# A change to a kernel

A Trainium2 kernel in raw Bass. Each change is traced through the code before it is run; then its result is given, and at the end why.

## The inputs

From the reference program:

~~~python
kernel_name = 'mk_sandwich_d1_jaxref_r4_25b3a3'
~~~

The reference program's inputs, by name, type and shape:

~~~text
L0_attn_x: float32 [16, 512, 256]
L0_attn_proj_local: float32 [256, 256]
L0_attn_proj_global: float32 [256, 256]
L0_attn_Wl_in: float32 [768, 256]
L0_attn_bl_in: float32 [768]
L0_attn_Wl_out: float32 [256, 256]
L0_attn_bl_out: float32 [256]
L0_attn_Wg_in: float32 [768, 256]
L0_attn_bg_in: float32 [768]
L0_attn_Wg_out: float32 [256, 256]
L0_attn_bg_out: float32 [256]
L0_attn_fusion_w: float32 [2]
L0_attn_ln_gamma: float32 [256]
L0_attn_ln_beta: float32 [256]
L0_ffn_w_router: float32 [256, 32]
L0_ffn_w_gate: float32 [32, 256, 256]
L0_ffn_w_up: float32 [32, 256, 256]
L0_ffn_w_down: float32 [32, 256, 256]
~~~

## The kernel

This version passes the check below. Parts that the changes do not touch are left out, as marked.

~~~python
import concourse.bass as bass
from concourse import mybir
from contextlib import ExitStack
E_PARTS_Q = (0, 0, 0, 1, 1, 2)
E_PARTS_K = (0, 1, 2, 0, 1, 0)
def attention_moe_program(nc, T, x, pT_l, pT_g, winT_l, winT_g, woT_l, woT_g, bqk_l, bqk_g, bv_l, bv_g,
                          bo_l, bo_g, fusion_w, gamma, beta, w_router, w_gate, w_up, w_down, out):
    f32, bf16, u32 = mybir.dt.float32, mybir.dt.bfloat16, mybir.dt.uint32
    ALU, ACT, AX = mybir.AluOpType, mybir.ActivationFunctionType, mybir.AxisListType
    P = 128
    D = 256
    NH, HD = 16, 16
    WIN = 256
    NW = T // WIN
    E = 32
# ... lines 16 to 19 left out
    UNITS = 24
    LU = 8
    GROUPS = 8
    NPART = 6 * HD
    KROWS = NPART + 3
    BROW = KROWS + 1
    CHUNKS = [(r, min(P, CAP - r)) for r in range(0, CAP, P)]
    NCH = len(CHUNKS)
    ROW = D + 4
    MEAN, RSTD, GATE, TOKEN = D, D + 1, D + 2, D + 3
    PIECES = [p_ for p_ in ((0, CAP // P, P), (CAP // P, 1, CAP % P)) if p_[1] * p_[2]]
# ... lines 31 to 33 left out
    def nth(w, per, k=0):
        i, c = w
        n = c * per + k + 1
        return n if i is None else i * (2 * per) + n
    def back(w, n=1):
        return (w[0], w[1] - n)
    def exists(w):
        return w[0] is not None or 0 <= w[1] < NW
    def num(w):
        return w[1] if w[0] is None else w[0] * 2 + w[1]
    def wait(eng, sem, w, per=1, k=0):
        if exists(w):
            eng.wait_ge(sem, nth(w, per, k))
    x_w = x.rearrange("b s f -> (b s) f").rearrange("(w q p) f -> w p q f", q=2, p=P)
# ... lines 48 to 50 left out
    with ExitStack() as ctx:
        def sb(name, shape, dt=f32, on=ctx):
            return on.enter_context(nc.sbuf_tensor(name, shape, dt))
        def sem(name):
            return ctx.enter_context(nc.semaphore(name))
# ... lines 56 to 59 left out
        onesb = sb("onesb", [P, P], bf16)
        iota_e = sb("iota_e", [P, E])
        mhalf = sb("mhalf", [P, 4])
        weff = sb("weff", [P, 2, 2, 3 * D])
        wo = sb("wo", [P, 4, D])
        bqk = sb("bqk", [P, 2, 4])
        bias_row = sb("bias_row", [P, D])
# ... lines 67 to 72 stand in the diff
        ve_e = sb("ve_e", [P, 2, NCH])
        rs_e = sb("rs_e", [P, 2, NCH])
        v_pad = sb("v_pad", [P, 2, 2, 2, NH, 32])
        xw = sb("xw", [P, 2, 2, D])
        xr = sb("xr", [P, 2, 2, D])
        xn = sb("xn", [P, 2, D])
        xnT = sb("xnT", [P, 2, WIN])
# ... lines 80 to 82 left out
        mx = sb("mx", [P, 2, 2, NH])
        mneg = sb("mneg", [P, 2, 2, NH])
        mparts = sb("mparts", [P, 2, 2, 3, NH], bf16)
        mT = sb("mT", [48, 2, WIN], bf16)
        OT = sb("OT", [P, 2, 4, WIN])
        rden = sb("rden", [P, 2, NH])
        On = sb("On", [P, 2, 2, D])
        OnT = sb("OnT", [P, 2, 2, WIN])
        fbuf = sb("fbuf", [P, 2, D])
        ybuf = sb("ybuf", [P, 2, D])
        xrow = sb("xrow", [P, 2, ROW])
        x1 = xrow[:, :, 0:D]
        left = sb("left", [P, 2])
        obuf = sb("obuf", [P, 2, D])
        xn2 = sb("xn2", [P, 2, D])
        xn2T = sb("xn2T", [P, 2, WIN])
# ... lines 99 to 110 left out
        base = sb("base", [P, E])
# ... lines 112 to 119 left out
        with ExitStack() as prep:
            pT = sb("pT", [P, 2, 2, D], on=prep)
            winT = sb("winT", [P, 2, 2, 3 * D], on=prep)
            bv = sb("bv", [P, 4], on=prep)
            bvb = sb("bvb", [P, 4, P], on=prep)
            bo = sb("bo", [P, 2, D], on=prep)
            fus = sb("fus", [P, 2], on=prep)
            fus_e = sb("fus_e", [P, 2], on=prep)
            fus_m = sb("fus_m", [P, 2], on=prep)
        with ExitStack() as attn:
            pt = sb("pt", [P, 8, 512], on=attn)
            stack = sb("stack", [P, 2, 2, 2, 8, 2, WIN], bf16, on=attn)
        with ExitStack() as experts:
            erows = sb("erows", [P, RING, NCH, ROW], on=experts)
            zb = sb("zb", [P, RING, NCH, D], on=experts)
            idx_e = sb("idx_e", [P, RING, NCH], u32, on=experts)
            eT = sb("eT", [P, 2, 2, CAP], on=experts)
            sg = sb("sg", [P, 2, CAP], on=experts)
# ... lines 138 to 145 stand in the diff
        fus_exp = sem("fus_exp")
        wo_ready = sem("wo_ready")
        bias_ps = sem("bias_ps")
        const_pool = sem("const_pool")
        const_dve = sem("const_dve")
        zeroed = sem("zeroed")
        x_in = [sem("x_in0"), sem("x_in1")]
# ... lines 153 to 166 left out
        v_ready = sem("v_ready")
        s1_full = sem("s1_full")
        s1_read = sem("s1_read")
# ... lines 170 to 215 left out
        oe_ready = sem("oe_ready")
        oe_out = [sem(f"oe_out{n}") for n in range(RING)]
        TR_USES = [("x2T", 3, x2T_ready, 1, 0), ("lg", 3, lg_ready, 1, 0), ("n_g0", 2, on_ready[1], 2, 0),
                   ("n_g1", 2, on_ready[1], 2, 1), ("mT_g", 1, mT_ready[1], 1, 0), ("oT_g", 2, onT_ready[1], 1, 0),
                   ("cs", 3, cs_read, 1, 0), ("op", 2, f_ready, 1, 0), ("n_l0", 1, on_ready[0], 2, 0),
                   ("n_l1", 1, on_ready[0], 2, 1), ("mT_l", 0, mT_ready[0], 1, 0), ("oT_l", 1, onT_ready[0], 1, 0)]
        PJ_USES = [("xnT", 0, xnT_ready, 1, 0), ("p0", 0, x32_ready, 4, 0), ("p1", 0, x32_ready, 4, 1),
                   ("p2", 0, x32_ready, 4, 2), ("p3", 0, x32_ready, 4, 3), ("v0", 0, v_ready, 2, 0),
                   ("v1", 0, v_ready, 2, 1)]
        AT = {"xnT": 0, "x2T": 0, "split_g": 0, "p0": 1, "lg": 1, "p1": 2, "top": 2, "p2": 3, "n_g0": 3, "p3": 4,
              "n_g1": 4, "norm0": 4, "v0": 5, "mT_g": 5, "gate": 5, "v1": 6, "oT_g": 6, "cs": 7, "op": 8, "split_l": 10,
              "f1": 10, "n_l0": 11, "n_l1": 12, "stats_y": 12, "mT_l": 13, "oT_l": 14, "z": 14, "stats_x1": 17, "xn2": 20,
# ... lines 228 to 234 stand in the diff
            eng.wait_ge(const_pool, 1)
            eng.wait_ge(sem, value)
        def wait_read(eng, uses, name, s, ago):
            at = [u[0] for u in uses].index(name)
            step, left = s, ago
            while left:
                at -= 1
                if at < 0:
                    at, step = len(uses) - 1, back(step)
                    if step[0] is None and step[1] < 0:
                        return
# ... lines 246 to 253 stand in the diff
            with eng.Fori(0, (NW - 6) // 2) as i:
                one((i, 4), 0)
                one((i, 5), 1)
            for s in range(NW - 2, NW + 3):
                one((None, s), s % 2)
        def expert_turns(eng, one, tail=0):
            turns = (E - RING) // RING
# ... lines 261 to 267 left out
        def eexists(e):
            return e[0] is not None or 0 <= e[1] < E
        def eth(e, per=1, k=0):
            i, n = e
            n = n * per + k + 1
            return n if i is None else i * (RING * per) + n
        def ering(e, size, per):
            i, n = e
            n = per * (n // size + 1)
            return n if i is None else i * (RING // size * per) + n
        def enum(e):
            return e[1] if e[0] is None else e[0] * RING + e[1]
        def alternate(w, per):
            i, n = w
            n = per * (n // 2 + 1)
            return n if i is None else i * per + n
        def stages(s):
            return [w if exists(w) else None for w in (s, back(s, 1), back(s, 2), back(s, 3))]
        def q_stack(par, b, h, lo, n, rows=KROWS):
            return stack[0:rows, par, b, 0, h % 8, h // 8, lo:lo + n]
        def k_stack(par, b, h, lo, n, rows=KROWS):
            return stack[0:rows, par, b, 1, h % 8, h // 8, lo:lo + n]
# ... lines 290 to 311 stand in the diff
            def expert_weights(e):
                r, before = e[1] % 3, (e[0], e[1] - 3)
                if eexists(before):
                    wait_alone(sp, gu_full, eth(before, 2, 1))
                for n in range(3):
                    if n == 2 and eexists(before):
                        wait_alone(sp, ye_full, eth(before))
                    sp.dma_start(ew[:, r, n, :, :], w_e[n][bass.ds(enum(e), 1)].rearrange("e p c f -> (e p) c f")
                                 ).then_inc((gu_in, gu_in, down_in)[n][r], 16)
            w_e = [w.rearrange("e (c p) f -> e p c f", p=P) for w in (w_gate, w_up, w_down)]
            def spread_parts(j, a, par):
                b, qk = j // 2, j % 2
                wait_alone(sp, lo_ready, nth(a, 4, j))
                for n, part in enumerate((E_PARTS_Q, E_PARTS_K)[qk]):
                    sp.dma_start(stack[HD * n:HD * n + HD, par, b, qk, :, :, :].rearrange("d h t n -> d h (t n)"),
                                 parts[:, j, part, :]).then_inc(spread[j], 16)
            def maxima_in(b, w, par):
                wait_alone(sp, mT_ready[b], nth(w, 1))
                sp.dma_start(stack[NPART:KROWS, par, b, 0, :, :, :].rearrange("r h t n -> r (h t) n"), mT[:, b, :]
                             ).then_inc(m_in[b], 16)
            def step(s, par):
                a, c, d, f = stages(s)
                ahead = back(s, -2)
                if a and (ahead[0] is not None or ahead[1] < NW):
                    wait_alone(sp, xn_ready, nth(a, 1))
                    sp.dma_start(xw[:, par, :, :], x_w[bass.ds(num(ahead), 1)].rearrange("w p q f -> (w p) q f")
                                 ).then_inc(x_in[par], 16)
                if a:
                    if exists(back(a, 2)):
                        wait_alone(sp, s2_full, nth(back(a, 2), UNITS, UNITS - 1))
# ... lines 342 to 348 left out
                if d:
                    if exists(back(d, 2)):
                        wait_alone(sp, x1_ready, nth(back(d, 2), 1))
                    sp.dma_start(xr[:, par, :, :], x_w[bass.ds(num(d), 1)].rearrange("w p q f -> (w p) q f")
                                 ).then_inc(xr_in[par], 16)
                if f:
                    wait_alone(sp, o_ready, nth(f, 1))
                    sp.dma_start(out_w[bass.ds(num(f), 1)].rearrange("w p q f -> (w p) q f"), obuf[:, :, :]).then_inc(o_out, 16)
                if a:
                    maxima_in(0, a, par)
                if s[0] is None and s[1] < 3:
                    for n in range(s[1], ZDMAS, 3):
                        zero_slots(n)
                if s[0] is None and s[1] == NW - 2:
                    for e in range(3):
                        expert_weights((None, e))
            steps(sp, step)
            sp.wait_ge(pv_full, GROUPS * NW)
            sp.wait_ge(scat, 32 * NW)
            rows_e = slots_d.rearrange("(e r) f -> e r f", e=E)
            def expert(e):
                r, before = e[1] % RING, (e[0], e[1] - RING)
                if eexists(before):
                    wait_alone(sp, oe_ready, eth(before))
                for n, (lo, m) in enumerate(CHUNKS):
                    sp.dma_start(erows[0:m, r, n, :], rows_e[bass.ds(enum(e), 1), lo:lo + m, :].rearrange("e r f -> (e r) f")
                                 ).then_inc(er_in[r], 16)
                if e[0] is not None or e[1] >= 3:
                    expert_weights(e)
            expert_turns(sp, expert)
            sp.wait_ge(o_out, 16 * NW)
            for r in range(RING):
                sp.wait_ge(oe_out[r], 16 * NCH * len(range(r, E, RING)))
        @block.gpsimd
        def _(pool):
# ... lines 384 to 389 left out
            pool.iota(left[:, :], pattern=[[-P, 2]], base=T, channel_multiplier=-1, allow_small_or_imprecise_dtypes=True)
            pool.iota(iota_e[:, :], pattern=[[1, E]], base=0, channel_multiplier=0, allow_small_or_imprecise_dtypes=True)
            pool.drain()
            for m in (ident, identb):
                pool.affine_select(out=m[:, :], in_=m[:, :], compare_op=ALU.not_equal, fill=1.0,
                                   base=0, pattern=[[-1, P]], channel_multiplier=1)
            pool.affine_select(out=tri[:, :], in_=tri[:, :], compare_op=ALU.is_gt, fill=0.0,
# ... lines 397 to 402 stand in the diff
                pool.tensor_tensor(rstd[:, n, :], ve[:, n, :], mhalf[:, 0:2], ALU.pow).then_inc(ln_rstd[n], 1)
            def remainder(j, a):
                wait(pool, hi_ready, a, 4, j)
                if j < 2:
                    wait(pool, mid_ready, back(a), 4, j + 2)
                else:
# ... lines 409 to 415 left out
            def step(s, par):
                a, c, d, f = stages(s)
                nxt = back(s, -1)
                if a:
                    for j in range(4):
                        remainder(j, a)
                        if j == 3 and (nxt[0] is not None or nxt[1] < NW):
# ... lines 423 to 433 left out
                if d:
                    inv_std(1, d)
                    wait(pool, n1_ready, d)
                    pool.tensor_tensor(ybuf[:, :, :], fbuf[:, :, :], gamma_row[:, :].unsqueeze(1).to_broadcast([P, 2, D]), ALU.mult)
                    pool.drain()
                    pool.tensor_tensor(ybuf[:, :, :], ybuf[:, :, :], beta_row[:, :].unsqueeze(1).to_broadcast([P, 2, D]), ALU.add
# ... lines 440 to 444 left out
                    wait(pool, xn2_ready, back(d))
                    pool.wait_ge(xr_in[par], xr_count(d))
                    pool.tensor_tensor(x1[:, :, :], ybuf[:, :, :], xr[:, par, :, :], ALU.add).then_inc(x1_ready, 1)
                    inv_std(3, d)
                    inv_std(4, d)
            def xr_count(d):
# ... lines 451 to 463 stand in the diff
            def expert(e):
                last, old = back(e), back(e, 2)
                if eexists(old):
                    r = old[1] % RING
                    pool.wait_ge(ne_ready, eth(old))
                    for lo, n, m in PIECES:
                        done = pool.tensor_tensor(zb[0:m, r, lo:lo + n, :], zb[0:m, r, lo:lo + n, :],
                                                  erows[0:m, r, lo:lo + n, 0:D], ALU.add)
                    done.then_inc(oe_ready, 1)
                    wait_alone(pool, oe_ready, eth(old))
                    for n, (lo, m) in enumerate(CHUNKS):
                        pool.indirect_dma_start(
                            out=out_t, out_offset=bass.IndirectOffsetOnAxis(ap=idx_e[0:m, r, n:n + 1], axis=0),
                            in_=zb[0:m, r, n, :], in_offset=None, bounds_check=T - 1, oob_is_err=False).then_inc(oe_out[r], 16)
                if eexists(last):
                    pool.wait_ge(ve_ready, eth(last))
                    pool.tensor_tensor(rs_e[:, last[1] % 2, :], ve_e[:, last[1] % 2, :], mhalf[:, 0:NCH], ALU.pow
                                       ).then_inc(rs_ready, 1)
# ... lines 482 to 487 stand in the diff
            for b in range(2):
                for c in range(2):
                    act.wait_ge(w_fold, n + 1)
                    act.activation(weff[:, b, c, 0:512].rearrange("p (x d h) -> p x d h", d=HD, h=8),
                                   banks[2 * (n // 2 % 2)][:, :].rearrange("p (x h d) -> p x d h", d=HD, h=8), ACT.Copy)
                    act.wait_ge(w_fold, n + 2)
                    act.activation(weff[:, b, c, 512:768], banks[2 * (n // 2 % 2) + 1][:, 0:256], ACT.Copy).then_inc(w_fold_out, 1)
                    n += 2
            def exps(u, c):
                wait(act, s2_full, c, UNITS, u)
                if u < 8:
                    wait(act, pv_full, back(c), GROUPS, 6 + u // 4)
                elif u < 16:
# ... lines 501 to 503 left out
                act.activation(pt[:, u % 8, :], S2[u % 2][:, :], ACT.Exp).then_inc(p_ready, 1)
            def values_out(g, c):
                wait(act, pv_full, c, GROUPS, g)
                b = g // 4
                wait(act, nrm_full[b], back(c), 2, 1)
                act.activation(OT[:, b, g % 4, :], PV[:, 0:WIN], ACT.Copy).then_inc(ot_ready, 1)
            def projected(j, a, par):
# ... lines 511 to 517 stand in the diff
                last.then_inc(x32_ready, 1)
            def v_out(q, a, par):
# ... lines 520 to 526 stand in the diff
                if exists(back(a)):
                    act.wait_ge(m_in[b], nth(back(a), 16, 15))
                act.activation(mT[:, b, :], TR[0:48, 0:WIN // 2].bitcast(bf16), ACT.Copy).then_inc(mT_ready[b], 1)
            def onT_out(b, w):
                wait(act, onT_full[b], w)
                wait(act, o_full, back(w))
                act.activation(OnT[:, b, :, :].rearrange("p t n -> p (t n)"), TR[:, :], ACT.Copy).then_inc(onT_ready[b], 1)
            def step(s, par):
                a, c, d, f = stages(s)
                for k in range(UNITS):
                    if c:
                        exps(k, c)
                        if k in GROUP_AT:
                            values_out(GROUP_AT[k], c)
                    if d and k == LAST_GROUP_AT:
                        values_out(GROUPS - 1, d)
# ... lines 543 to 549 stand in the diff
                        act.activation(xn2T[:, :, :].rearrange("p c n -> p (c n)"), TR[:, :], ACT.Copy).then_inc(x2T_ready, 1)
                    for j in range(4):
                        if a and k == AT[f"p{j}"]:
                            projected(j, a, par)
                    if c and k == AT["mT_g"]:
                        maxima_out(1, c)
                    for q in range(2):
                        if a and k == AT[f"v{q}"]:
                            v_out(q, a, par)
                    if d and k == AT["oT_g"]:
                        onT_out(1, d)
                    if f and k == AT["gate"]:
# ... lines 562 to 571 left out
            def transposed(e):
                act.wait_ge(eT_full, eth(e))
                for c in range(2):
                    last = act.activation(eT[:, e[1] % 2, c, :], banks[c][:, 0:CAP], ACT.Copy)
                last.then_inc(eT_ready, 1)
            def expert(e):
                for m in range(2):
# ... lines 579 to 581 left out
                    act.activation(sg[:, m, :], banks[2 + 2 * m][:, 0:CAP], ACT.Silu).then_inc(sg_ready, 1)
# ... lines 583 to 587 left out
        def _(dve):
            dve.memset(zeros[:, :], 0.0)
            dve.memset(base[:, :], 0.0)
            dve.memset(mv_e[:, :, :, :], 0.0)
            dve.memset(v_pad[:, :, :, :, :, :], 0.0)
            dve.drain()
            for p_ in range(2):
                for q in range(2):
# ... lines 596 to 602 stand in the diff
            dve.drain()
            dve.tensor_scalar(fus_m[:, 0:1], fus_m[:, 1:2], -1.0, None, ALU.mult).then_inc(fus_sem, 1)
            dve.wait_ge(fus_exp, 1)
            dve.reduce_sum(fus_m[:, 1:2], fus_e[:, :], AX.X)
            dve.drain()
            dve.reciprocal(fus_m[:, 1:2], fus_m[:, 1:2])
            dve.drain()
            dve.tensor_scalar(fus_e[:, :], fus_e[:, :], fus_m[:, 1:2], None, ALU.mult)
            dve.drain()
            for b in range(2):
                dve.tensor_scalar(wo[:, 2 * b:2 * b + 2, :], wo[:, 2 * b:2 * b + 2, :], fus_e[:, b:b + 1], None, ALU.mult)
                dve.tensor_scalar(bo[:, b, :], bo[:, b, :], fus_e[:, b:b + 1], None, ALU.mult)
            dve.drain()
            dve.tensor_tensor(bias_row[:, :], bo[:, 0, :], bo[:, 1, :], ALU.add).then_inc(wo_ready, 1)
# ... lines 617 to 626 stand in the diff
                    dve.bn_stats(bst[:, n, q, :], src[:, q, :])
                dve.drain()
                for q in range(2):
                    dve.bn_aggr(mv[:, n, q, :], bst[:, n, q, :])
                dve.drain()
                dve.tensor_scalar(ve[:, n, :], mv[:, n, :, 1], EPS, None, ALU.add).then_inc(ln_var[n], 1)
            def norm(n, dst, src, sem, w):
                wait(dve, ln_rstd[n], w)
                for q in range(2):
                    last = dve.tensor_scalar(dst[:, q, :], src[:, q, :], mv[:, n, q, 0:1], rstd[:, n, q:q + 1],
                                             ALU.subtract, ALU.mult)
                last.then_inc(sem, 1)
            def first_stats(w, par):
                dve.wait_ge(x_in[par], alternate(w, 16))
                stats(0, xw[:, par, :, :], w)
            def first_norm(w, par):
                wait(dve, xnT_full, back(w))
                norm(0, xn, xw[:, par, :, :], xn_ready, w)
            def high_part(j, a):
                wait(dve, x32_ready, a, 4, j)
                if exists(back(a)):
                    dve.wait_ge(spread[j], nth(back(a), 96, 95))
                dve.tensor_copy(parts[:, j, 0, :], x32[:, j % 2, :]).then_inc(hi_ready, 1)
            def mid_part(j, a):
                wait(dve, rest_ready, a, 4, j)
                dve.tensor_copy(parts[:, j, 1, :], rest[:, j % 2, :]).then_inc(mid_ready, 1)
            def maximum(u, a):
# ... lines 654 to 664 stand in the diff
                wait(dve, mT_full[b], back(a))
                dve.tensor_scalar(mparts[:, b, :, 0, :], mx[:, b, :, :], -1.0, None, ALU.mult)
                dve.drain()
                dve.scalar_tensor_tensor(mneg[:, b, :, :], mx[:, b, :, :], -1.0, mparts[:, b, :, 0, :], ALU.mult, ALU.subtract)
                dve.drain()
                dve.tensor_copy(mparts[:, b, :, 1, :], mneg[:, b, :, :])
                dve.drain()
                dve.tensor_tensor(mparts[:, b, :, 2, :], mneg[:, b, :, :], mparts[:, b, :, 1, :], ALU.subtract
                                  ).then_inc(mparts_ready[b], 1)
            def normalise(b, q, w):
                wait(dve, nrm_full[b], w, 2, q)
                src = TR[:, :].rearrange("p (h m) -> p h m", m=32)
                dve.reciprocal(rden[:, b, :], src[:, :, HD])
                dve.drain()
                wait(dve, onT_full[b], back(w))
                dve.tensor_tensor(On[:, b, q, :].rearrange("p (h d) -> p h d", d=HD), src[:, :, 0:HD],
                                  rden[:, b, :].unsqueeze(2).to_broadcast([P, NH, HD]), ALU.mult).then_inc(on_ready[b], 1)
            def route_top(d):
                wait(dve, lg_full, d)
                wait(dve, gsum_ready, back(d))
                dve.tensor_copy(lg[:, :, :], TR[:, 0:2 * E].rearrange("p (q e) -> p q e", q=2))
                dve.drain()
                for q in range(2):
                    dve.max(top[:, q, :], lg[:, q, :])
                dve.drain()
# ... lines 690 to 692 left out
                dve.drain()
                dve.tensor_copy(idx_f[:, :], top_i[:, :, 0])
                dve.drain()
# ... lines 696 to 699 left out
            def route_slot(d):
                wait(dve, cs_full, d)
                dve.tensor_tensor(pos[:, :, :], TR[:, 0:2 * E].rearrange("p (q e) -> p q e", q=2),
                                  base[:, :].unsqueeze(1).to_broadcast([P, 2, E]), ALU.add)
                wait(dve, gsum_ready, d)
                dve.reciprocal(gate1[:, :], gsum[:, :])
                dve.drain()
                dve.tensor_tensor(base[:, :], TR[:, 2 * E:3 * E], base[:, :], ALU.add).then_inc(cs_read, 1)
                dve.tensor_tensor(posh[:, :, :], pos[:, :, :], hot[:, :, :], ALU.mult)
                dve.drain()
                dve.reduce_sum(pos1[:, :], posh[:, :, :], AX.X)
                dve.drain()
                dve.tensor_scalar(okf[:, :], pos1[:, :], float(CAP), None, ALU.is_lt)
                dve.scalar_tensor_tensor(slotf[:, :], idx_f[:, :], float(CAP), pos1[:, :], ALU.mult, ALU.add)
                dve.drain()
# ... lines 715 to 717 left out
                dve.drain()
# ... lines 719 to 721 left out
                dve.tensor_scalar(left[:, :], left[:, :], -float(WIN), None, ALU.add)
            def step(s, par):
                a, c, d, f = stages(s)
                nxt = back(s, -1)
                first = a and (nxt[0] is not None or nxt[1] < NW)
                for k in range(UNITS):
# ... lines 728 to 745 left out
                    if first and k == AT["norm0"]:
                        first_stats(nxt, 1 - par)
                    if first and k == AT["norm0"] + 1:
                        first_norm(nxt, 1 - par)
                    if f and k == AT["cs"]:
                        route_slot(f)
                    if a and k == AT["split_l"]:
                        split_maxima(0, a)
                    if a:
                        for u in S1_AT.get(k, ()):
                            maximum(u, a)
                    if d and k == AT["op"]:
                        wait(dve, o_full, d)
                        wait(dve, y_ready, back(d))
                        dve.tensor_tensor(fbuf[:, :, :], TR[:, :].rearrange("p (q f) -> p q f", q=2),
                                          bias_row[:, :].unsqueeze(1).to_broadcast([P, 2, D]), ALU.add).then_inc(f_ready, 1)
                        dve.drain()
# ... lines 763 to 778 left out
                    if d and k == AT["stats_xn2"]:
                        dve.drain()
# ... lines 781 to 784 left out
            def norms(e):
# ... lines 786 to 789 left out
                for lo, n, m in PIECES:
                    dve.tensor_scalar(idx_e[0:m, r, lo:lo + n], erows[0:m, r, lo:lo + n, TOKEN], -1.0, float(T), ALU.mult, ALU.add)
                for n, (lo, m) in enumerate(CHUNKS):
                    last = dve.tensor_scalar(zb[0:m, r, n, :], erows[0:m, r, n, 0:D], erows[0:m, r, n, MEAN:MEAN + 1],
                                             erows[0:m, r, n, RSTD:RSTD + 1], ALU.subtract, ALU.mult)
                last.then_inc(xe_ready, 1)
            def expert(e):
# ... lines 797 to 799 left out
                if eexists(old):
                    r, b = old[1] % RING, old[1] % 2
                    dve.wait_ge(rs_ready, eth(old))
                    for n, (lo, m) in enumerate(CHUNKS):
# ... lines 804 to 806 left out
                if eexists(e):
                    for m in range(2):
                        dve.wait_ge(sg_ready, eth(e, 2, m))
                        dve.tensor_tensor(hT[:, e[1] % 2, m, :], banks[3 + 2 * m][:, 0:CAP], sg[:, m, :], ALU.mult).then_inc(h_ready, 1)
                if eexists(last):
                    r, b = last[1] % RING, last[1] % 2
                    dve.wait_ge(ye_full, eth(last))
                    for n, (lo, m) in enumerate(CHUNKS):
                        done = dve.scalar_tensor_tensor(zb[0:m, r, n, :], banks[6 + n // 2][0:m, n % 2 * D:(n % 2 + 1) * D],
                                                        erows[0:m, r, n, GATE:GATE + 1], zb[0:m, r, n, :], ALU.mult, ALU.add)
                    done.then_inc(ze_ready, 1)
                    dve.drain()
                    for n, (lo, m) in enumerate(CHUNKS):
                        dve.bn_stats(bst_e[0:m, n, :], zb[0:m, r, n, :])
                    dve.drain()
                    for n, (lo, m) in enumerate(CHUNKS):
                        dve.bn_aggr(mv_e[0:m, b, n, :], bst_e[0:m, n, :])
                    dve.drain()
                    dve.tensor_scalar(ve_e[:, b, :], mv_e[:, b, :, 1], EPS, None, ALU.add).then_inc(ve_ready, 1)
            norms((None, 0))
# ... lines 827 to 833 stand in the diff
                    if n >= 4:
                        pe.wait_ge(w_fold_out, n // 2 - 1)
                    for half, (lo, width) in enumerate(((0, 512), (512, 256))):
                        for kc in range(2):
                            last = pe.matmul(banks[2 * (n // 2 % 2) + half][:, 0:width], pT[:, b, kc, c * P:(c + 1) * P],
                                             winT[:, b, kc, lo:lo + width], start=(kc == 0), stop=(kc == 1))
                        last.then_inc(w_fold, 1)
                    n += 2
            pe.wait_ge(wo_ready, 1)
# ... lines 843 to 849 stand in the diff
                if u == 0:
                    for j in (0, 1):
                        pe.wait_ge(spread[j], nth(c, 96, 95))
                    pe.wait_ge(m_in[0], nth(c, 16, 15))
                if u == LU:
                    for j in (2, 3):
                        pe.wait_ge(spread[j], nth(c, 96, 95))
                    pe.wait_ge(m_in[1], nth(c, 16, 15))
                if u >= 2:
                    wait(pe, p_ready, c, UNITS, u - 2)
                else:
                    wait(pe, p_ready, back(c), UNITS, UNITS - 2 + u)
                bank = S2[u % 2]
                if u < LU:
                    pe.matmul(bank[:, :], identb[:, :], tri[:, :].unsqueeze(1).to_broadcast([P, 4, P]), start=True, stop=False)
                    for h2 in range(2):
                        for j in range(2):
                            h = 2 * u + h2
                            last = pe.matmul(bank[:, (2 * h2 + j) * P:(2 * h2 + j + 1) * P], k_stack(par, 0, h, j * P, P),
                                             q_stack(par, 0, h, j * P, P), start=False, stop=(h2 == 1 and j == 1))
                else:
                    diagonal = bank[:, :].rearrange("p (a n) -> p a n", n=P)[:, 0:4:3, :]
                    pe.matmul(diagonal, identb[:, :], tri[:, :].unsqueeze(1).to_broadcast([P, 2, P]), start=True, stop=False)
                    for kb in range(2):
                        for qb in range(2):
                            last = pe.matmul(bank[:, (2 * kb + qb) * P:(2 * kb + qb + 1) * P],
                                             k_stack(par, 1, u - LU, kb * P, P, BROW), q_stack(par, 1, u - LU, qb * P, P, BROW),
                                             start=False, stop=(kb == 1 and qb == 1))
                last.then_inc(s2_full, 1)
            def values(g, c, par):
                wait(pe, ot_ready, c if g else back(c), GROUPS, (g - 1) % GROUPS)
                if g < 4:
                    wait(pe, p_ready, c, UNITS, 2 * g + 1)
                    for j in range(2):
                        for h4 in range(4):
                            last = pe.matmul(PV[32 * h4:32 * h4 + 32, j * P:(j + 1) * P], v_pad[:, par, j, 0, 4 * g + h4, :],
                                             pt[:, (2 * g + h4 // 2) % 8, (2 * (h4 % 2) + j) * P:(2 * (h4 % 2) + j + 1) * P],
                                             start=True, stop=True)
                else:
                    u0 = LU + 4 * (g - 4)
                    wait(pe, p_ready, c, UNITS, u0 + 3)
                    for kb in range(2):
                        for h4 in range(4):
                            last = pe.matmul(PV[32 * h4:32 * h4 + 32, 0:WIN], v_pad[:, par, kb, 1, 4 * (g - 4) + h4, :],
# ... lines 894 to 901 stand in the diff
                                         xnT[:, c, :], start=(c == 0), stop=(c == 1))
                last.then_inc(pj_full, 1)
# ... lines 904 to 910 stand in the diff
                if u == 0:
                    for j in (0, 1):
                        pe.wait_ge(spread[j], nth(a, 96, 95))
# ... lines 914 to 924 stand in the diff
                            last = pe.matmul(bank[:, (2 * n + j) * P:(2 * n + j + 1) * P], q_stack(par, 0, 2 * u + n, j * P, P, NPART),
                                             k_stack(par, 0, 2 * u + n, j * P, P, NPART), start=True, stop=True)
                        elif j == 0:
                            last = pe.matmul(bank[:, n * WIN:(n + 1) * WIN], q_stack(par, 1, u - LU, n * P, P, NPART),
                                             k_stack(par, 1, u - LU, 0, WIN, NPART), start=True, stop=True)
                last.then_inc(s1_full, 1)
            def four_transposes(src, sem_full):
                for n in range(4):
                    last = pe.transpose(TR[:, n * P:(n + 1) * P], src(n), ident[:, :])
                last.then_inc(sem_full, 1)
            def maxima_T(b, a, s):
                pe.wait_ge(const_pool, 1)
                wait_read(pe, TR_USES, ("mT_l", "mT_g")[b], s, 1)
                wait_alone(pe, mparts_ready[b], nth(a, 1))
                trb = TR[:, :].bitcast(bf16)
# ... lines 940 to 943 left out
                wait_read(pe, TR_USES, f"n_{'lg'[b]}{q}", s, 1)
                wait(pe, ot_ready, w, GROUPS, 3 + 4 * b)
                four_transposes(lambda n: OT[:, b, n, q * P:(q + 1) * P], nrm_full[b])
            def out_T(b, w, s):
                wait_read(pe, TR_USES, f"oT_{'lg'[b]}", s, 1)
                wait(pe, on_ready[b], w, 2, 1)
# ... lines 950 to 955 stand in the diff
                        if k in GROUP_AT:
                            values(GROUP_AT[k], c, 1 - par)
# ... lines 958 to 966 stand in the diff
                    if f and k == AT["x2T"]:
                        wait_read(pe, TR_USES, "x2T", s, 1)
                        wait(pe, xn2_ready, f)
                        four_transposes(lambda n: xn2[:, n % 2, n // 2 * P:(n // 2 + 1) * P], x2T_full)
                    if a and k == AT["p0"]:
                        wait(pe, xnT_ready, a)
                    for j in range(4):
# ... lines 974 to 978 left out
                    if f and k == AT["lg"]:
                        wait_read(pe, TR_USES, "lg", s, 1)
                        wait(pe, x2T_ready, f)
                        for q in range(2):
                            for n in range(2):
                                last = pe.matmul(TR[:, q * E:(q + 1) * E], xn2T[:, n, q * P:(q + 1) * P], wr[:, n, :],
# ... lines 985 to 991 left out
                    if c and k == AT["mT_g"]:
                        maxima_T(1, c, s)
                    if d and k == AT["oT_g"]:
                        out_T(1, d, s)
                    if f and k == AT["cs"]:
                        wait_read(pe, TR_USES, "cs", s, 1)
                        wait(pe, hot_ready, f)
                        pe.matmul(TR[:, 0:E], earlier[:, :], hot[:, 0, :], start=True, stop=True)
                        pe.matmul(TR[:, E:2 * E], earlier[:, :], hot[:, 1, :], start=True, stop=False)
                        pe.matmul(TR[:, E:2 * E], onesb[:, :], hot[:, 0, :], start=False, stop=True)
                        pe.matmul(TR[:, 2 * E:3 * E], onesb[:, :], hot[:, 0, :], start=True, stop=False)
                        pe.matmul(TR[:, 2 * E:3 * E], onesb[:, :], hot[:, 1, :], start=False, stop=True).then_inc(cs_full, 1)
                    if d and k == AT["op"]:
# ... lines 1005 to 1007 left out
                        for q in range(2):
                            for n in range(4):
                                last = pe.matmul(TR[:, q * D:(q + 1) * D], OnT[:, n // 2, n % 2, q * P:(q + 1) * P], wo[:, n, :],
# ... lines 1011 to 1016 left out
                    if a:
                        for u in S1_AT.get(k, ()):
                            row_scores(u, a, par)
            steps(pe, step)
            def transposes(e):
# ... lines 1022 to 1024 left out
                for c in range(2):
                    for n, (lo, m) in enumerate(CHUNKS):
                        last = pe.transpose(banks[c][:, lo:lo + m], zb[0:m, e[1] % RING, n, c * P:(c + 1) * P], ident[0:m, 0:m])
                last.then_inc(eT_full, 1)
            def gate_up(e):
                pe.wait_ge(gu_in[e[1] % 3], ering(e, 3, 32))
                pe.wait_ge(eT_ready, eth(e))
                for m in range(2):
                    if eexists(back(e)):
                        pe.wait_ge(h_ready, eth(back(e), 2, m))
                    for n in range(2):
                        for c in range(2):
                            last = pe.matmul(banks[2 + 2 * m + n][:, 0:CAP], ew[:, e[1] % 3, n, c, m * P:(m + 1) * P], eT[:, e[1] % 2, c, :],
                                             start=(c == 0), stop=(c == 1))
                    last.then_inc(gu_full, 1)
            def down(e):
# ... lines 1041 to 1044 left out
                for n, (lo, m) in enumerate(CHUNKS):
                    for c in range(2):
                        last = pe.matmul(banks[6 + n // 2][0:m, n % 2 * D:(n % 2 + 1) * D], hT[:, e[1] % 2, c, lo:lo + m],
# ... lines 1048 to 1059 left out
def kernel(**inputs):
# ... lines 1061 to 1067 left out
    for name, a in arrays.items():
        args[name] = nc.dram_tensor(name, a.shape, mybir.dt.from_np(a.dtype), kind="ExternalInput").ap()
    args["out"] = nc.dram_tensor("out", shape, mybir.dt.float32, kind="ExternalOutput").ap()
# ... lines 1071 to 1073 left out
def layouts(inputs):
# ... lines 1075 to 1085 left out
    out["fusion_w"] = a["fusion_w"]
    out["gamma"] = a["ln_gamma"]
    out["beta"] = a["ln_beta"]
    for n in ("w_router", "w_gate", "w_up", "w_down"):
        out[n] = a[n]
    return out
~~~

## The check

Each version is built for the chip and then run in the instruction-level simulator with its race detector on. The run must end, and the outputs must be finite and agree with the reference within bounds. A version can fail by a data race, a semaphore race, a deadlock, NaN or inf, wrong values, a read of memory that it has not written, or a refusal by the build. The simulator fills memory that was never written with NaN and refuses most reads of bytes that still belong to an earlier tile.

## Change 1, to the kernel above

~~~diff
--- before.py
+++ after.py
@@ -67,6 +67,7 @@
         gamma_row = sb("gamma_row", [P, D])
         beta_row = sb("beta_row", [P, D])
         wr = sb("wr", [P, 2, E])
+        behind = sb("behind", [BROW - NPART, 3, 2, P], bf16)
         zeros = sb("zeros", [P, ROW])
         ew = sb("ew", [P, 3, 3, 2, D])
         mv_e = sb("mv_e", [P, 2, NCH, 2])
@@ -138,8 +139,11 @@
             hT = sb("hT", [P, 2, 2, CAP], on=experts)
             bst_e = sb("bst_e", [P, NCH, 6], on=experts)
         banks = [ctx.enter_context(nc.psum_tensor(f"bank{n}", [P, 512], f32)) for n in range(8)]
-        S1, S2, PV, PJ, TR = banks[0:2], banks[2:4], banks[4], banks[5:7], banks[7]
+        S2, PV, PJ, TR = banks[2:4], banks[4], banks[5:7], banks[7]
+        S1 = PJ + banks[0:2]
         w_in = sem("w_in")
+        wo_in = sem("wo_in")
+        behind_in = sem("behind_in")
         w_fold = sem("w_fold")
         w_fold_out = sem("w_fold_out")
         fus_sem = sem("fus_sem")
@@ -228,7 +232,7 @@
               "stats_xn2": 22, "o_norm": 1}
         GROUP_AT = {3: 0, 5: 1, 7: 2, 9: 3, 13: 4, 17: 5, 21: 6}
         LAST_GROUP_AT = 1
-        S1_AT = {6: (0, 1), 7: (2, 3), 8: (4, 5), 9: (6, 7), 10: (8, 9), 11: (10, 11), **{k: (k,) for k in range(12, 24)}}
+        S1_AT = {**{k: (2 * k - 14, 2 * k - 13) for k in range(7, 14)}, **{k: (k,) for k in range(14, 24)}}
         def wait_alone(eng, sem, value):
             if not isinstance(value, int):
                 value = eng.to_reg(value)
@@ -246,8 +250,8 @@
                 w = back(step, uses[at][1])
                 left -= exists(w)
             eng.wait_ge(uses[at][2], nth(w, uses[at][3], uses[at][4]))
-        def pj_bank(name, par):
-            return PJ[([u[0] for u in PJ_USES].index(name) + par) % 2]
+        def pj_bank(name):
+            return PJ[[u[0] for u in PJ_USES].index(name) % 2]
         def steps(eng, one):
             for s in range(4):
                 one((None, s), s % 2)
@@ -290,22 +294,23 @@
         block = ctx.enter_context(nc.Block())
         @block.sync
         def _(sp):
-            for b, (p_, w_, o_, k_, v_, c_) in enumerate(((pT_l, winT_l, woT_l, bqk_l, bv_l, bo_l),
-                                                          (pT_g, winT_g, woT_g, bqk_g, bv_g, bo_g))):
+            for w in range(2):
+                sp.dma_start(xw[:, w, :, :], x_w[w]).then_inc(x_in[w], 16)
+            for b, (p_, w_) in enumerate(((pT_l, winT_l), (pT_g, winT_g))):
                 sp.dma_start(pT[:, b, :, :], p_.rearrange("(c p) n -> p c n", p=P)).then_inc(w_in, 16)
                 sp.dma_start(winT[:, b, :, :], w_.rearrange("(c p) n -> p c n", p=P)).then_inc(w_in, 16)
-                sp.dma_start(wo[:, 2 * b:2 * b + 2, :], o_.rearrange("(c p) n -> p c n", p=P)).then_inc(w_in, 16)
-                sp.dma_start(bqk[:, b, :], k_).then_inc(w_in, 16)
-                sp.dma_start(bv[:, 2 * b:2 * b + 2], v_).then_inc(w_in, 16)
-                sp.dma_start(bo[:, b, :], c_.partition_broadcast(P)).then_inc(w_in, 16)
-            sp.dma_start(fus[:, :], fusion_w.partition_broadcast(P)).then_inc(w_in, 16)
-            sp.dma_start(gamma_row[:, :], gamma.partition_broadcast(P)).then_inc(w_in, 16)
-            sp.dma_start(beta_row[:, :], beta.partition_broadcast(P)).then_inc(w_in, 16)
-            sp.dma_start(wr[:, :, :], w_router.rearrange("(c p) n -> p c n", p=P)).then_inc(w_in, 16)
-            for w in range(2):
-                sp.dma_start(xw[:, w, :, :], x_w[w]).then_inc(x_in[w], 16)
+            sp.dma_start(gamma_row[:, :], gamma.partition_broadcast(P)).then_inc(wo_in, 16)
+            sp.dma_start(beta_row[:, :], beta.partition_broadcast(P)).then_inc(wo_in, 16)
+            sp.dma_start(wr[:, :, :], w_router.rearrange("(c p) n -> p c n", p=P)).then_inc(wo_in, 16)
             sp.wait_ge(w_fold, 8)
+            sp.wait_ge(bias_ps, 1)
             sp.wait_ge(const_dve, 1)
+            sp.wait_ge(const_pool, 1)
+            for p_ in range(2):
+                for kind, (b, qk, lo, hi) in enumerate(((0, 1, NPART, KROWS), (1, 1, NPART, BROW), (1, 0, KROWS, BROW))):
+                    sp.dma_start(stack[lo:hi, p_, b, qk, :, :, :].rearrange("r h t n -> r (h t) n"),
+                                 behind[lo - NPART:hi - NPART, kind, :, :].rearrange("r a n -> r (a n)").unsqueeze(1).to_broadcast([hi - lo, NH, WIN])
+                                 ).then_inc(behind_in, 16)
             def zero_slots(n):
                 dst = slots_d.rearrange("(p g) f -> p g f", p=P)[:, n * ZREP:min((n + 1) * ZREP, NSLOT // P), :]
                 sp.dma_start(dst, zeros[:, :].unsqueeze(1).to_broadcast(list(dst.shape))).then_inc(zeroed, 16)
@@ -397,6 +402,11 @@
                                base=0, pattern=[[-1, P]], channel_multiplier=1)
             pool.affine_select(out=earlier[:, :], in_=earlier[:, :], compare_op=ALU.is_gt, fill=0.0,
                                base=0, pattern=[[1, P]], channel_multiplier=-1)
+            pool.memset(behind[:, :, :, :], 1.0)
+            pool.drain()
+            for kind, tile in ((1, 0), (2, 1)):
+                pool.affine_select(out=behind[:, kind, tile, :], in_=behind[:, kind, tile, :], compare_op=ALU.not_equal, fill=0.0,
+                                   base=-(BROW - 1 - NPART), pattern=[[0, P]], channel_multiplier=1)
             pool.drain().then_inc(const_pool, 1)
             def inv_std(n, w):
                 wait(pool, ln_var[n], w)
@@ -451,13 +461,6 @@
                 i, n = d
                 n = 16 * (n // 2 + 1)
                 return n if i is None else i * 16 + n
-            pool.wait_ge(const_dve, 2)
-            for p_ in range(2):
-                for qk, base0, step_a in ((0, 7, -4), (1, 3, 4)):
-                    rows = stack[NPART:BROW, p_, 1, qk, :, :, :].rearrange("r h t (a n) -> r (h t) a n", a=2)
-                    last = pool.affine_select(out=rows, in_=rows, compare_op=ALU.not_equal, fill=0.0, base=base0,
-                                              pattern=[[0, NH], [step_a, 2], [0, P]], channel_multiplier=-1)
-            pool.drain().then_inc(const_pool, 1)
             inv_std(0, (None, 0))
             steps(pool, step)
             pool.wait_ge(o_out, 16 * NW)
@@ -482,6 +485,12 @@
             expert_turns(pool, expert, tail=2)
         @block.scalar
         def _(act):
+            act.dma_start(fus[:, :], fusion_w.partition_broadcast(P)).then_inc(wo_in, 16)
+            for b, (o_, k_, v_, c_) in enumerate(((woT_l, bqk_l, bv_l, bo_l), (woT_g, bqk_g, bv_g, bo_g))):
+                act.dma_start(bv[:, 2 * b:2 * b + 2], v_).then_inc(wo_in, 16)
+                act.dma_start(bqk[:, b, :], k_).then_inc(wo_in, 16)
+                act.dma_start(wo[:, 2 * b:2 * b + 2, :], o_.rearrange("(c p) n -> p c n", p=P)).then_inc(wo_in, 16)
+                act.dma_start(bo[:, b, :], c_.partition_broadcast(P)).then_inc(wo_in, 16)
             act.wait_ge(fus_sem, 1)
             act.activation(fus_e[:, :], fus[:, :], ACT.Exp, bias=fus_m[:, 0:1]).then_inc(fus_exp, 1)
             n = 0
@@ -511,7 +520,7 @@
                 wait(act, pj_full, a, 4, j)
                 wait(act, rest_ready, a if j >= 2 else back(a), 4, (j - 2) % 4)
                 b, qk = j // 2, j % 2
-                bank = pj_bank(f"p{j}", par)
+                bank = pj_bank(f"p{j}")
                 for t in range(2):
                     last = act.activation(x32[:, j % 2, t * WIN:(t + 1) * WIN], bank[:, t * WIN:(t + 1) * WIN], ACT.Identity,
                                           bias=bqk[:, b, 2 * qk + t:2 * qk + t + 1], scale=QSCALE if qk == 0 else 1.0)
@@ -520,7 +529,7 @@
                 wait(act, v_full, a, 2, q)
                 wait(act, pv_full, back(a, 2), GROUPS, GROUPS - 1)
                 act.activation(v_pad[:, par, q, :, :, 0:HD],
-                               pj_bank(f"v{q}", par)[:, :].rearrange("p (b h d) -> p b h d", b=2, d=HD), ACT.Copy
+                               pj_bank(f"v{q}")[:, :].rearrange("p (b h d) -> p b h d", b=2, d=HD), ACT.Copy
                                ).then_inc(v_ready, 1)
             def maxima_out(b, a):
                 wait(act, mT_full[b], a)
@@ -543,7 +552,7 @@
                     if a and k == AT["xnT"]:
                         wait(act, xnT_full, a)
                         wait(act, v_full, back(a), 2, 1)
-                        act.activation(xnT[:, :, :].rearrange("p c n -> p (c n)"), pj_bank("xnT", par)[:, :], ACT.Copy
+                        act.activation(xnT[:, :, :].rearrange("p c n -> p (c n)"), pj_bank("xnT")[:, :], ACT.Copy
                                        ).then_inc(xnT_ready, 1)
                     if f and k == AT["x2T"]:
                         wait(act, x2T_full, f)
@@ -596,7 +605,7 @@
                     for b in range(2):
                         dve.memset(v_pad[:, p_, q, b, :, HD:HD + 1], 1.0)
             dve.drain().then_inc(const_dve, 1)
-            dve.wait_ge(w_in, 16 * 16)
+            dve.wait_ge(wo_in, 16 * 12)
             dve.tensor_copy(bvb[:, :, :], bv[:, :].unsqueeze(2).to_broadcast([P, 4, P]))
             dve.reduce_max(fus_m[:, 1:2], fus[:, :], AX.X)
             dve.tensor_scalar(bqk[:, :, 0:2], bqk[:, :, 0:2], QSCALE, None, ALU.mult)
@@ -617,10 +626,6 @@
             dve.wait_ge(bias_ps, 1)
             dve.drain()
             dve.tensor_tensor(bias_row[:, :], TR[:, 0:D], bias_row[:, :], ALU.add)
-            dve.wait_ge(w_fold, 8)
-            for p_ in range(2):
-                for b in range(2):
-                    dve.memset(stack[NPART:BROW, p_, b, :, :, :, :].rearrange("r x h t n -> r (x h t n)"), 1.0)
             dve.drain().then_inc(const_dve, 1)
             def stats(n, src, w):
                 for q in range(2):
@@ -654,11 +659,11 @@
                 wait(dve, s1_full, a, UNITS, u)
                 if u < LU:
                     dst = mx[:, 0, :, :].rearrange("p q (h t) -> p t h q", t=2)[:, u // 4, (2 * u) % 8:(2 * u) % 8 + 2, :]
-                    src = S1[u % 2][:, :].rearrange("p (h q n) -> p h q n", h=2, q=2)
+                    src = S1[u % 4][:, :].rearrange("p (h q n) -> p h q n", h=2, q=2)
                 else:
                     h = u - LU
                     dst = mx[:, 1, :, 2 * (h % 8) + h // 8]
-                    src = S1[u % 2][:, :].rearrange("p (q n) -> p q n", q=2)
+                    src = S1[u % 4][:, :].rearrange("p (q n) -> p q n", q=2)
                 dve.reduce_max(dst, src, AX.X).then_inc(s1_read, 1)
             def split_maxima(b, a):
                 dve.drain()
@@ -827,7 +832,7 @@
             expert_turns(dve, expert, tail=2)
         @block.tensor
         def _(pe):
-            pe.wait_ge(w_in, 16 * 16)
+            pe.wait_ge(w_in, 16 * 4)
             n = 0
             for b in range(2):
                 for c in range(2):
@@ -843,7 +848,7 @@
             for c in range(4):
                 last = pe.matmul(TR[:, 0:D], bvb[:, c, :], wo[:, c, :], start=(c == 0), stop=(c == 3))
             last.then_inc(bias_ps, 1)
-            pe.wait_ge(const_pool, 2)
+            pe.wait_ge(const_pool, 1)
             pe.wait_ge(w_fold_out, 4)
             pe.wait_ge(const_dve, 2)
             def scores(u, c, par):
@@ -894,8 +899,9 @@
                                              pt[:, (u0 + h4) % 8, kb * WIN:(kb + 1) * WIN], start=(kb == 0), stop=(kb == 1))
                 last.then_inc(pv_full, 1)
             def project(j, a, s, par):
-                wait_read(pe, PJ_USES, f"p{j}", s, 2)
-                bank, b, qk = pj_bank(f"p{j}", par), j // 2, j % 2
+                if j:
+                    wait_read(pe, PJ_USES, f"p{j}", s, 2)
+                bank, b, qk = pj_bank(f"p{j}"), j // 2, j % 2
                 for t in range(2):
                     for c in range(2):
                         last = pe.matmul(bank[:, t * WIN:(t + 1) * WIN], weff[:, b, c, qk * D + t * P:qk * D + (t + 1) * P],
@@ -904,7 +910,7 @@
             def project_v(q, a, s, par):
                 wait_read(pe, PJ_USES, f"v{q}", s, 2)
                 for c in range(2):
-                    last = pe.matmul(pj_bank(f"v{q}", par)[:, :], xnT[:, c, q * P:(q + 1) * P], weff[:, :, c, 2 * D:3 * D],
+                    last = pe.matmul(pj_bank(f"v{q}")[:, :], xnT[:, c, q * P:(q + 1) * P], weff[:, :, c, 2 * D:3 * D],
                                      start=(c == 0), stop=(c == 1))
                 last.then_inc(v_full, 1)
             def row_scores(u, a, par):
@@ -914,11 +920,13 @@
                 if u == LU:
                     for j in (2, 3):
                         pe.wait_ge(spread[j], nth(a, 96, 95))
-                if u >= 2:
-                    wait(pe, s1_read, a, UNITS, u - 2)
-                else:
-                    wait(pe, s1_read, back(a), UNITS, UNITS - 2 + u)
-                bank = S1[u % 2]
+                if u >= 4:
+                    wait(pe, s1_read, a, UNITS, u - 4)
+                elif u >= 2:
+                    wait(pe, s1_read, back(a), UNITS, UNITS - 4 + u)
+                elif u == 0:
+                    wait(pe, v_ready, a, 2, 1)
+                bank = S1[u % 4]
                 for n in range(2):
                     for j in range(2):
                         if u < LU:
@@ -950,6 +958,8 @@
                 four_transposes(lambda n: On[:, b, n % 2, n // 2 * P:(n // 2 + 1) * P], onT_full[b])
             def step(s, par):
                 a, c, d, f = stages(s)
+                if s[0] is None and s[1] == 1:
+                    pe.wait_ge(behind_in, 6 * 16)
                 for k in range(UNITS):
                     if c:
                         scores(k, c, 1 - par)
@@ -958,9 +968,9 @@
                     if d and k == LAST_GROUP_AT:
                         values(GROUPS - 1, d, par)
                     if a and k == AT["xnT"]:
-                        wait_read(pe, PJ_USES, "xnT", s, 2)
+                        wait(pe, s1_read, back(a), UNITS, UNITS - 3)
                         wait(pe, xn_ready, a)
-                        bank = pj_bank("xnT", par)
+                        bank = pj_bank("xnT")
                         for n in range(4):
                             last = pe.transpose(bank[:, n * P:(n + 1) * P], xn[:, n % 2, n // 2 * P:(n // 2 + 1) * P], ident[:, :])
                         last.then_inc(xnT_full, 1)
~~~

### Trace

1. The hunks in diff order, contents only.
 - New SBUF `behind`, [4, 3, 2, 128] bf16 (BROW 100, NPART 96, KROWS 99).
 - `S1 = PJ + banks[0:2]`, so S1 is banks 5, 6, 0, 1. New semaphores `wo_in` and `behind_in`.
 - `S1_AT` becomes k 7..13 with two units each, then k 14..23 with one each.
 - `pj_bank` loses its parity.
 - SP: x loads first, four `w_in` loads, three `wo_in` loads, then waits and six DMAs from `behind` into `stack`.
 - Pool: builds `behind`; its old `affine_select` on `stack` goes, with the wait `const_dve, 2` and the second `const_pool` increment.
 - ACT: nine DMAs on `wo_in`; three `pj_bank` calls.
 - DVE: waits `wo_in` at 192; the `stack` memset and its `w_fold` wait go; `maximum` reads `S1[u % 4]`.
 - PE: `w_in` at 64, `const_pool` at 1, no `wait_read` for p0, new waits in `row_scores`, `behind_in` at step 1, `s1_read` before xnT.

2. Load counts. `w_in` gets pT and winT for two branches, 4*16 = 64, and PE waits for 64. `wo_in` gets 3 from SP, and 1 + 2*4 = 9 from ACT, so 12*16 = 192, which DVE awaits. Both waits ask for the full total, so the partial-count hazard the Trainium skill describes for DMAs sharing a semaphore does not arise. ACT reads `fus` only after `fus_sem`, which DVE raises after `wo_in`. PE reads `wr` after `const_dve, 2`, which is also behind `wo_in`. Closed.

3. Does `behind` hold the old constants? `base=-(BROW-1-NPART)` is -3 with channel multiplier 1, so partition 3 gets 0 in kind 1 tile 0 and kind 2 tile 1. The removed code had k zero where 3+4a-p = 0 (p 3, a 0) and q zero where 7-4a-p = 0 (p 3, a 1). These match. Rows 96..98 of q come from `maxima_in`; row 99 of branch 0 is never read, since the local reads use KROWS rows. Shapes are [3 or 4 or 1, 16, 256] on both sides, and the broadcast is on the source. The DMAs are issued after `const_pool, 1`, which follows a Pool drain. Closed.

4. pT and winT take 4096 + 12288 = 16384 bytes, as does `pt`, so if the two scopes start at one address `stack` begins over bv, bvb, bo, fus, fus_e and fus_m, 4136 bytes. Those lie in the first 8192 bytes, par 0, branch 0, q. SP also waits `bias_ps, 1`, which follows PE's reads of bvb and, through `wo_ready`, DVE's reads of bo and fus_e. `w_fold, 8` covers pT and winT. The readers, `scores`, start at step 1, where PE has `pe.wait_ge(behind_in, 6 * 16)`; 2*3 DMAs give 96. Row 99 of q is not among the rows 96..98 written by `maxima_in`, so those two writers are disjoint.

5. PSUM sharing between PJ and S1. Per step: xnT bank 5, p0 bank 6, p1 5, p2 6, p3 5, v0 6, v1 5. Unit 0 takes bank 5 and waits `v_ready` for q = 1; ACT reads v0 before v1, in its strict FIFO, so bank 6 for unit 1 is covered too. Units 2 and 3 take banks 0 and 1 and wait the previous window's reads 22 and 23; in the first window `w_fold_out, 4` covers the folding. Unit u >= 4 waits read u-4, same bank. Middle trip: unit 13 uses bank 6 and waits read 9, also bank 6. Last trip: units 20 and 21 are the last on banks 5 and 6; next step xnT waits `UNITS - 3` = 21, which covers both, so p0 needs no wait of its own. p1 goes two uses back to xnT, v1 to p3. No bank conflict found.

6. Can the new waits form a cycle? PE at k 7 waits v1's copy, which ACT does at k 6; that copy needs PE's v1 projection at k 6 and group 7 of window a-2, which PE computes at k 1 of this step. xnT at k 0 needs DVE's unit 21, from k 21 of the previous step. Neither points forward on the printed lines.

7. Does the moved `S1_AT` still feed its consumers on DVE? With LU = 8, the local units are 0..7. Old table: k 6 (0,1), 7 (2,3), 8 (4,5), 9 (6,7). New table: k 7 gives 0,1; k 8 gives 2,3; k 9 gives 4,5; k 10 gives 6,7. The consumer is `split_maxima(0, a)`, at `"split_l": 10`, a line the diff leaves alone. In DVE's `step`, in printed order:
 `if a and k == AT["split_l"]: split_maxima(0, a)`
 then
 `if a: for u in S1_AT.get(k, ()): maximum(u, a)`.
 So at k 10 the split is issued ahead of units 6 and 7. The `dve.drain()` opening it can only wait for earlier instructions, not for those two.

8. What does the split read? `dve.tensor_scalar(mparts[:, b, :, 0, :], mx[:, b, :, :], -1.0, ...)` takes all 16 columns of `mx[:, 0]`. Unit 6 writes, through `"p q (h t) -> p t h q"`, t = 6//4 = 1, h = 12 % 8 = 4..5; unit 7 writes t = 1, h = 6..7. Local heads 12..15 are therefore unwritten in the first window when the split reads them. Could something else have written them? The printed DVE memsets are of zeros, base, mv_e and v_pad; no printed line writes `mx` other than `maximum`. `mx` is allocated outside the scopes that share space. Some Pool lines are left out and are not guessed at.

9. Where does it go? The never-written bytes are NaN in the simulator. They pass to `mparts`, through PE to `mT`, and by `maxima_in` into rows 96..98 of q for branch 0. `scores` multiplies those rows by the ones of k, so S2 for heads 12..15 of window 0 is NaN, then Exp, then the output. In later windows the columns hold the previous window's maxima; subtracting a stale maximum cancels in the softmax short of overflow, so window 0 is the decisive one.

10. The global branch: units 8..23 end at k 23, and `split_g` is at k 0 of the next step on c, after them. Unit 8 comes at k 11, after the split. Only the local split is one k too early.

11. Weighing. Loads, constant rows, bank sharing and semaphore totals close on printed lines. The split at k 10 precedes units 6 and 7 on one in-order queue, so it happens on every schedule, in the first step. The likely form is NaN carried from unwritten `mx` columns; a checker that names the uninitialised read itself would report it under that heading, and the rest of the risk is a left-out initialisation. The forecast is failure by NaN.

Verdict before the run: it produces NaN or inf (chance of passing: 4 in 100).

### Result

The version read memory that it had not written, or went out of bounds.

~~~text
RuntimeError: Attempt to read data for sbuf tensor mx (id: 34) accessed memory that's partially uninitialized
~~~

## Trying a fix

Steps 7 and 8 of the trace found this. The partially uninitialized `mx` of the message is `mx[:, 0]`: `split_maxima(0, a)` at k 10 precedes units 6 and 7. The repair moves `"split_l"` to 11, keeping the new `S1_AT`.

~~~diff
--- before.py
+++ after.py
@@ -228,5 +228,5 @@
                    ("v1", 0, v_ready, 2, 1)]
         AT = {"xnT": 0, "x2T": 0, "split_g": 0, "p0": 1, "lg": 1, "p1": 2, "top": 2, "p2": 3, "n_g0": 3, "p3": 4,
-              "n_g1": 4, "norm0": 4, "v0": 5, "mT_g": 5, "gate": 5, "v1": 6, "oT_g": 6, "cs": 7, "op": 8, "split_l": 10,
+              "n_g1": 4, "norm0": 4, "v0": 5, "mT_g": 5, "gate": 5, "v1": 6, "oT_g": 6, "cs": 7, "op": 8, "split_l": 11,
               "f1": 10, "n_l0": 11, "n_l1": 12, "stats_y": 12, "mT_l": 13, "oT_l": 14, "z": 14, "stats_x1": 17, "xn2": 20,
               "stats_xn2": 22, "o_norm": 1}
~~~

At k 11 the split follows all eight local maxima, and its opening drain completes them. `mT_l` stays at k 13, so PE waits only for DVE work from k 11 or earlier; no cycle appears. Counts and space stay unchanged. The remaining risk is a left-out DVE line that leaned on the drains at k 10, or a second fault in bank sharing or the new DMAs that this stop hid. Chance of passing: 88 in 100.

The patched version passed the check.

The pass confirms the order cure: with the split at k 11, all eight local units are issued first. The patched version was not run on a chip. No part of the change is undone; the split gives up one k of lead over `"mT_l": 13`. The forecast's "PE waits only for DVE work from k 11 or earlier" is false: past the first steps, PE at k 13 also waits for `on_ready[0]` of `n_l1`, at k 12. No second place shows the slip.

## Why change 1 failed

The deciding rule, from the order of DVE's `step`, is that the local split's k must exceed the k of the last local `maximum` here, because within one k the split is issued first and both belong to the same step. The global split comes at k 0 of the next step, after its units. Before the change the old `S1_AT` kept it, with 9 < 10.

A chip has the fault too, since program order alone makes it subtract, for local heads 12 to 15, leftover bytes in window 0 and the previous window's maxima later. A moderate stale shift cancels in softmax; arbitrary bytes may not.

The trace in hindsight. The cause was reached, but the predicted form was not: the run stopped at the read of `mx` itself. Steps 7 and 8 decided it, and they hold.

Step 11 is false in "The likely form is NaN carried from unwritten `mx` columns": the simulator refused the partially uninitialized read, so no NaN was carried. Its alternative, the read named under its own heading, is what happened. Step 9 is false for the same reason in "They pass to `mparts`": the read of `mx` was refused, so its path to the output was not run.

Step 8 left a doubt over unprinted Pool lines. The message names no columns, but together with the repair, which moves only the split, it shows that nothing had initialised them by then. Recounted and correct: totals 64, 192 and 96, 16384 and 4136 bytes, and the bank sequence. The patched version keeps those parts and passes, without settling them for a chip.

To carry over. When a change moves producers later or consumers earlier in a hand-written schedule, check each consumer's slot against the last producer's, including which of the two is issued first within an equal slot. Check the first trip, when nothing older fills the buffer, and the later ones, when a stale value can hide the fault.
